# A change to a kernel

A Trainium2 kernel in raw Bass. Each change is traced through the code before it is run; then its result is given, and at the end why.

## The inputs

From the reference program:

~~~python
kernel_name = 'mk_macaron_d1_jaxref_r8_a003cd'
_drawn_inputs = setup_inputs
def setup_inputs(seed: int=0):
    np.random.seed(seed)
    _w = jnp.asarray
    def _L0_attn_setup():
        import jax, jax.numpy as jnp
        import numpy as np
        B, T = (4, 256)
        D_MODEL = 128
        N_HEADS = 8
        HEAD_DIM = 32
        KV_LRANK = 64
        def _orthogonalize_per_head(w):
            chunks = w.reshape(N_HEADS, HEAD_DIM, D_MODEL)
            def ns(m):
                A = m @ m.T
                Bm = 1.5 * jnp.eye(HEAD_DIM, dtype=m.dtype) - 0.5 * A
                return Bm @ m
            return jax.vmap(ns)(chunks).reshape(w.shape)
        key = jax.random.key(seed)
        ks = jax.random.split(key, 6)
        def lin(k, out_dim, in_dim):
            bound = 1.0 / np.sqrt(in_dim)
            return jax.random.uniform(k, (out_dim, in_dim), jnp.float32, -bound, bound)
        Wq = _orthogonalize_per_head(lin(ks[0], N_HEADS * HEAD_DIM, D_MODEL))
        return {'x': jax.random.normal(ks[1], (B, T, D_MODEL), jnp.float32), 'Wq': Wq, 'Wkv_down': lin(ks[2], KV_LRANK, D_MODEL), 'Wk_up': lin(ks[3], N_HEADS * HEAD_DIM, KV_LRANK), 'Wv_up': lin(ks[4], N_HEADS * HEAD_DIM, KV_LRANK), 'Wo': lin(ks[5], D_MODEL, N_HEADS * HEAD_DIM)}
    _L0_attn_in = _L0_attn_setup()
    def _L0_ffn_setup():
        import jax, jax.numpy as jnp
        import numpy as np
        B, S, D, H, O, E, K = (4, 256, 128, 256, 128, 8, 2)
        key = jax.random.key(seed)
        ks = jax.random.split(key, 8)
        x = jax.random.normal(ks[0], (B, S, D), dtype=jnp.float32)
        gate_w = jax.random.uniform(ks[1], (E, D), dtype=jnp.float32, minval=-1, maxval=1) * np.sqrt(6.0 / D)
        gate_b = jnp.zeros((E,), dtype=jnp.float32)
        w1 = jax.random.uniform(ks[2], (E, D, H), dtype=jnp.float32, minval=-1, maxval=1) * np.sqrt(6.0 / D)
        b1 = jnp.zeros((E, H), dtype=jnp.float32)
        w2 = jax.random.uniform(ks[3], (E, H, O), dtype=jnp.float32, minval=-1, maxval=1) * np.sqrt(6.0 / H)
        b2 = jnp.zeros((E, O), dtype=jnp.float32)
        return {'x': x, 'gate_w': gate_w, 'gate_b': gate_b, 'w1': w1, 'b1': b1, 'w2': w2, 'b2': b2}
    _L0_ffn_in = _L0_ffn_setup()
    _d = {'L0_attn_x': _L0_attn_in['x'], 'L0_attn_Wq': _L0_attn_in['Wq'], 'L0_attn_Wkv_down': _L0_attn_in['Wkv_down'], 'L0_attn_Wk_up': _L0_attn_in['Wk_up'], 'L0_attn_Wv_up': _L0_attn_in['Wv_up'], 'L0_attn_Wo': _L0_attn_in['Wo'], 'L0_ffn_gate_w': _L0_ffn_in['gate_w'], 'L0_ffn_gate_b': _L0_ffn_in['gate_b'], 'L0_ffn_w1': _L0_ffn_in['w1'], 'L0_ffn_b1': _L0_ffn_in['b1'], 'L0_ffn_w2': _L0_ffn_in['w2'], 'L0_ffn_b2': _L0_ffn_in['b2']}
    _x0 = _d['L0_attn_x']
    _d['L0_attn_x'] = jax.random.normal(jax.random.fold_in(jax.random.key(seed), 1), (16, 512, 128), dtype=_x0.dtype)
    del _x0
    return _d
def setup_inputs(seed=0):
    import zlib
    import numpy as np
    out = dict(_drawn_inputs(seed))
    spreads = {'L0_ffn_gate_b': (0.0, 0.1), 'L0_ffn_b1': (0.0, 0.1), 'L0_ffn_b2': (0.0, 0.1)}
    factors = {'L0_attn_Wq': 4.04, 'L0_attn_Wk_up': 3.886}
    for name, (base, spread) in spreads.items():
        noise = np.random.default_rng([zlib.crc32(name.encode()), seed]).standard_normal(out[name].shape)
        drawn = base * np.exp(spread * noise) if base else spread * noise
        out[name] = jnp.asarray(drawn.astype(out[name].dtype))
    for name, factor in factors.items():
        out[name] = (out[name] * factor).astype(out[name].dtype)
    return out
~~~

## The kernel

This version passes the check below. Parts that the changes do not touch are left out, as marked.

~~~python
from contextlib import ExitStack
import concourse.bass as bass
from concourse import mybir
from concourse.alu_op_type import AluOpType as ALU
F32 = mybir.dt.float32
F32R = mybir.dt.float32r
I32 = mybir.dt.int32
ACT = mybir.ActivationFunctionType
AX = mybir.AxisListType
P = 128
EPS = 1e-5
RSQRT_MAGIC = 0x5F3759DF
NEWTON_STEPS = 3
EXPERTS, UNITS = 8, 16
TILES, HEADS, GROUP = 4, 8, 4
GROUPS = HEADS // GROUP
LAG = 3
def turn_steps(t, batches):
    slots = [[] for _ in range(2 * UNITS)]
    def put(slot, stage, batch, name, k=0):
        if 0 <= batch < batches:
            slots[slot].append((stage, batch, name, k))
    for half, stage, b in ((0, "A", t), (UNITS, "C", t - 2)):
        for u in range(UNITS):
            if u % 2 == 0 and u // 2 + 1 < EXPERTS:
                put(half + u, stage, b, "gb", u // 2 + 1)
            put(half + u, stage, b, "h", u)
            if u >= LAG:
                put(half + u, stage, b, "y", u - LAG)
    for half, stage, b in ((UNITS, "A", t), (0, "C", t - 3)):
        for i in range(LAG):
            put(half + i, stage, b, "y", UNITS - LAG + i)
        put(half + LAG - 1, stage, b, "fix")
        put(half + 5, stage, b, "back")
    put(6, "C", t - 3, "store")
    put(UNITS + 5, "A", t + 1, "load")
    b = t - 1
    for n in range(2):
        put(2 + n, "B", b, "v", n)
    for n in range(HEADS * TILES):
        put(n // 2, "B", b, "max", n)
    put(10, "B", b, "mrow", 0)
    put(UNITS + 2, "B", b, "mrow", 1)
    for n in range(HEADS * TILES):
        put(UNITS + n // 2, "B", b, "s", n)
    late = [(3, "pv", 0), (5, "pv", 1), (7, "pv", 2), (9, "pv", 3), (12, "sum", 0), (13, "pv", 4), (14, "pv", 5),
            (15, "pv", 6), (17, "pv", 7), (21, "sum", 1), (23, "wo", 0), (24, "back", 0)]
    for g, start in enumerate((5, 15)):
        for kt in range(1, TILES):
            late += [(start + 2 * (kt - 1) + j // 2, "add", (g * TILES + kt) * GROUP + j) for j in range(GROUP)]
    for at, name, k in late:
        if at < UNITS:
            put(UNITS + at, "B", b, name, k)
        else:
            put(at - UNITS, "B", b - 1, name, k)
    for at, stage, b in ((8, "C", t - 2), (UNITS + 8, "A", t + 1)):
        put(at, stage, b, "norm")
        put(at + 2, stage, b, "xT")
        put(at + 4, stage, b, "logits")
        put(at + 6, stage, b, "gT")
        put(at + 7, stage, b, "gb", 0)
    put(UNITS + 6, "B", t, "norm")
    put(UNITS + 8, "B", t, "xT")
    put(UNITS + 9, "B", t, "q", 0)
    put(UNITS + 10, "B", t, "k", 0)
    put(UNITS + 15, "B", t, "q", 1)
    put(0, "B", t - 1, "k", 1)
    return [step for slot in slots for step in slot]
def start_steps():
    return [("A", 0, n, 0) for n in ("load", "norm", "xT", "logits", "gT", "gb")]
ADDS = {
    "d_full": {"xT": 1, "logits": 2, "gT": 1, "h": 1, "back": 1, "q": 1, "k": 1, "max": 1, "mrow": 1, "sum": 1},
    "a_full": {"gb": 1, "v": 1, "s": 1, "wo": 1},
    "xn_done": {"norm": 1},
    "lg_done": {"logits": 1},
    "ex_done": {"logits": 1},
    "g_done": {"logits": 1},
    "hh_done": {"h": 1},
    "hl_done": {"h": 1},
    "y_used": {"y": 1},
    "y_full": {"fix": 1},
    "yT_done": {"fix": 1},
    "q_stacked": {"q": 16 * 3 * GROUP},
    "k_stacked": {"k": 16 * 3 * GROUP},
    "m_stacked": {"mrow": 32},
    "p_used": {"pv": 1},
    "p_added": {"add": 1},
    "o_read": {"sum": 1},
    "o_done": {"sum": 1},
    "x_in": {"load": 16},
    "x_out": {"store": 16},
}
ADDS["d_done"] = ADDS["d_full"]
ADDS["a_done"] = ADDS["a_full"]
def macaron_kernel(nc, x, wq, wkv_down, wk_up, wv_up, wo, gate_w, gate_b, w1, b1, w2, b2, out):
    BATCHES, TOKENS, D = x.shape
    HID = w1.shape[2]
    RANK = wkv_down.shape[0]
    HD = wq.shape[0]
    DH = HD // HEADS
    SCALE = float(DH) ** -0.5
    assert D == P and TOKENS == TILES * P and HID == 2 * P and HD == GROUPS * P and w1.shape[0] == EXPERTS
    STACK = 3 * DH
    KROWS = STACK + 2
    GROWS = 72
    D_RING, A_RING, X_RING = 3, 3, 4
    H_RING, GB_RING, P_RING = 4, 4, TILES
    FIRST_LOOPED, LAST_LOOPED = 3, BATCHES - 2
    LOOPS = LAST_LOOPED - FIRST_LOOPED + 1
    turns = [turn_steps(t, BATCHES) for t in range(BATCHES + 3)]
    before = start_steps() + [st for t in range(FIRST_LOOPED) for st in turns[t]]
    body = turns[FIRST_LOOPED]
    after = [st for t in range(LAST_LOOPED + 1, BATCHES + 3) for st in turns[t]]
    per_body = {sem: sum(adds.get(st[2], 0) for st in body) for sem, adds in ADDS.items()}
    assert per_body["d_full"] % D_RING == 0 and per_body["a_full"] % A_RING == 0
    counts = {}
    for sem, adds in ADDS.items():
        n = 0
        for st in start_steps() + [st for steps in turns for st in steps]:
            n += adds.get(st[2], 0)
            if st[2] in adds:
                counts[sem, st] = n
    with ExitStack() as ctx:
        def sb(name, shape, dt=F32):
            return ctx.enter_context(nc.sbuf_tensor(name, shape, dt))
        def sem(name):
            return ctx.enter_context(nc.semaphore(name))
        X = sb("X", [P, X_RING, TILES, D])
        w1h, w1l = sb("w1h", [P, EXPERTS * HID], F32R), sb("w1l", [P, EXPERTS * HID], F32R)
        w2h, w2l = sb("w2h", [P, UNITS, D], F32R), sb("w2l", [P, UNITS, D], F32R)
        wqkv_h, wqkv_l = sb("wqkv_h", [P, 3, HD], F32R), sb("wqkv_l", [P, 3, HD], F32R)
        wo_h, wo_l = sb("wo_h", [P, GROUPS, D], F32R), sb("wo_l", [P, GROUPS, D], F32R)
        gw_h, gw_l = sb("gw_h", [P, EXPERTS], F32R), sb("gw_l", [P, EXPERTS], F32R)
        neg_b1 = sb("neg_b1", [P, UNITS])
        b1_masked = sb("b1_masked", [P, UNITS, EXPERTS])
# ... lines 136 to 152 left out
        gT = {s: sb("gT" + s, [GROWS, TOKENS], F32R) for s in "AC"}
        gb = sb("gb", [P, GB_RING, TOKENS])
        hg = sb("hg", [P, H_RING, TOKENS])
        hh, hl = sb("hh", [P, H_RING, TOKENS], F32R), sb("hl", [P, H_RING, TOKENS], F32R)
        yT, yT_B = sb("yT", [P, TOKENS]), sb("yT_B", [P, TOKENS])
        nat_h, nat_l = sb("nat_h", [P, 2, TOKENS], F32R), sb("nat_l", [P, 2, TOKENS], F32R)
        qs, ks = sb("qs", [KROWS, HEADS, TOKENS], F32R), sb("ks", [KROWS, HEADS, TOKENS], F32R)
        V = sb("V", [P, TILES, HD])
        neg_m = sb("neg_m", [P, TILES, HEADS])
        mrow_h, mrow_l = sb("mrow_h", [GROUP, TOKENS], F32R), sb("mrow_l", [GROUP, TOKENS], F32R)
        probs = sb("probs", [P, P_RING, GROUP, TOKENS])
        rden, o_n = sb("rden", [P, TOKENS]), sb("o_n", [P, TOKENS])
        o_h, o_l = sb("o_h", [P, GROUPS, TOKENS], F32R), sb("o_l", [P, GROUPS, TOKENS], F32R)
        pick_f = hg[0:GROWS, 0:2, :].rearrange("p a n -> p (a n)").rearrange("p (e n) -> p e n", e=EXPERTS)
        up_T = hg[0:RANK, 2, :]
        w1_raw = probs[:, 0, :, :].rearrange("p a n -> p (a n)")
        w2_raw = probs[:, 1, :, :].rearrange("p a n -> p (a n)").rearrange("p (u d) -> p u d", u=UNITS)
        wq_raw = probs[:, 2, 0, 0:GROUPS * D].rearrange("p (g d) -> p g d", g=GROUPS)
        wo_raw = probs[:, 2, 0, 256:256 + HD]
        wk_raw = probs[:, 2, 1, 0:GROUPS * RANK].rearrange("p (g r) -> p g r", g=GROUPS)
# ... lines 173 to 176 left out
        dve_ring = [ctx.enter_context(nc.psum_tensor(f"dve_ring{i}", [P, TOKENS], F32)) for i in range(D_RING)]
        act_ring = [ctx.enter_context(nc.psum_tensor(f"act_ring{i}", [P, TOKENS], F32)) for i in range(A_RING)]
        y_bank = ctx.enter_context(nc.psum_tensor("y_bank", [P, TOKENS], F32))
        o_bank = ctx.enter_context(nc.psum_tensor("o_bank", [P, TOKENS], F32))
        S = {name: sem(name) for name in ADDS}
        d_full, d_done, a_full, a_done = S["d_full"], S["d_done"], S["a_full"], S["a_done"]
        weights_in = sem("weights_in")
        consts_made = sem("consts_made")
        setup_pe = sem("setup_pe")
        setup_dve = sem("setup_dve")
        link = sem("link")
        pool_link = sem("pool_link")
        class At:
            def __init__(self, step, turn):
                self.stage, _, self.name, self.k = self.step = step
                self.turn = turn
                self.batch = step[1] if turn is None else turn + step[1]
            def count(self, name, step=None, k=None, back=0, batch=0, stage=None):
                def key(turn):
                    return (name, (stage or self.stage, self.step[1] + batch + turn, step or self.name,
                                   self.k if k is None else k))
                if self.turn is None:
                    return counts.get(key(0), 0) - back
                n = counts[key(0)] - back
                assert all(counts[key(i)] - back == n + i * per_body[name] for i in range(LOOPS)), (name, self.step)
                return n + self.turn * per_body[name]
            def bank(self, name, ring):
                return (counts[name, self.step] - ADDS[name][self.name]) % ring
        def x_place(eng, at):
            return at.batch % X_RING if at.turn is None else eng.snap(at.batch % X_RING)
        def wait(eng, semaphore, value):
            if isinstance(value, int) and value <= 0:
                return
            eng.wait_ge(semaphore, value)
        def walk(eng, does):
            for step in before:
                if step[2] in does:
                    does[step[2]](At(step, None))
            with eng.Fori(0, LOOPS) as turn:
                for step in body:
                    if step[2] in does:
                        does[step[2]](At(step, turn))
            for step in after:
                if step[2] in does:
                    does[step[2]](At(step, None))
        block = ctx.enter_context(nc.Block())
        @block.sync
        def _(sp):
            x_v = x.rearrange("b (p n) d -> b p n d", n=TILES)
            out_v = out.rearrange("b (p n) d -> b p n d", n=TILES)
            for dst, src in (
                (wq_raw, wq.rearrange("(g p) d -> p g d", p=P)), (wo_raw, wo),
                (wk_raw, wk_up.rearrange("(g p) r -> p g r", p=P)),
                (wv_raw, wv_up.rearrange("(g p) r -> p g r", p=P)),
                (down_raw, wkv_down), (gw_raw, gate_w),
                (b1_raw, b1.rearrange("e (h p) -> (e h) p", p=P)),
                (w2_raw, w2.rearrange("e (h p) d -> p (e h) d", p=P)),
                (w1_raw.rearrange("p (e h) -> p e h", e=EXPERTS), w1.rearrange("e p h -> p e h")),
                (b2_sb[:], b2),
            ) + tuple((gate_bias[:, n, :], gate_b.partition_broadcast(P)) for n in range(TILES)):
                sp.dma_start(dst, src).then_inc(weights_in, 16)
            def load(at):
                place = x_place(sp, at)
                if at.turn is None:
                    wait(sp, S["xn_done"], at.count("xn_done", "norm", batch=-1))
                wait(sp, S["x_out"], at.count("x_out", "store", stage="C", batch=-X_RING))
                sp.dma_start(X[:, place, :, :], x_v[at.batch]).then_inc(S["x_in"], 16)
            def qk(at):
                sp.wait_ge(d_done, at.count("d_done"))
                kind, g = "qk".index(at.name), at.k
                stack = (qs, ks)[kind]
                halves = ((nat_h, nat_h, nat_l), (nat_h, nat_l, nat_h))[kind]
                for j in range(GROUP):
                    for r, half in enumerate(halves):
                        sp.dma_start(stack[r * DH:(r + 1) * DH, g * GROUP + j, :].bitcast(F32),
                                     half[j * DH:(j + 1) * DH, kind, :].bitcast(F32)).then_inc(S[at.name + "_stacked"], 16)
            def mrow(at):
                sp.wait_ge(d_done, at.count("d_done"))
                for r, row in enumerate((mrow_h, mrow_l)):
                    sp.dma_start(qs[STACK + r:STACK + r + 1, at.k * GROUP:(at.k + 1) * GROUP, :].rearrange("p h n -> p (h n)")
                                 .bitcast(F32), row[:].bitcast(F32)).then_inc(S["m_stacked"], 16)
            def store(at):
                place = x_place(sp, at)
                sp.wait_ge(d_done, at.count("d_done", "back", 0))
                sp.dma_start(out_v[at.batch], X[:, place, :, :]).then_inc(S["x_out"], 16)
            walk(sp, {"load": load, "q": qk, "k": qk, "mrow": mrow, "store": store})
            sp.wait_ge(S["x_out"], 16 * BATCHES)
        WEIGHT_DMAS = 10 + TILES
        @block.gpsimd
        def _(pool):
            pool.memset(ident[:], 0.0).then_inc(pool_link, 1)
            pool.memset(pick_f, 0.0).then_inc(pool_link, 1)
            pool.memset(ones[:], 1.0)
            for e in range(EXPERTS):
                pool.memset(first_wins[:, :, e:e + 1], float(EXPERTS - e))
            pool.wait_ge(pool_link, 2)
            pool.affine_select(out=ident[:], in_=ident[:], compare_op=ALU.not_equal, fill=1.0, base=0,
                               pattern=[[-1, P]], channel_multiplier=1)
            pool.affine_select(out=pick_f, in_=pick_f, compare_op=ALU.not_equal, fill=1.0, base=0,
                               pattern=[[-1, EXPERTS], [0, P]], channel_multiplier=1).then_inc(pool_link, 1)
            pool.wait_ge(pool_link, 3)
            pool.affine_select(out=pick_f, in_=pick_f, compare_op=ALU.not_equal, fill=1.0, base=-64,
                               pattern=[[-1, EXPERTS], [0, P]], channel_multiplier=1).then_inc(consts_made, 1)
            def h(at):
                slot = at.k % H_RING
                pool.wait_ge(S["hh_done"], at.count("hh_done"))
                pool.tensor_tensor(hl[:, slot, :], hg[:, slot, :], hh[:, slot, :].bitcast(F32),
                                   ALU.subtract).then_inc(S["hl_done"], 1)
            def add(at):
                m, j = divmod(at.k, GROUP)
                kt = m % TILES
                pool.wait_ge(S["p_used"], at.count("p_used", "pv", m))
                if kt > 1:
                    pool.wait_ge(S["p_added"], at.count("p_added", "add", at.k - GROUP))
                pool.tensor_tensor(probs[:, kt, j, :], probs[:, kt - 1, j, :], probs[:, kt, j, :],
                                   ALU.add).then_inc(S["p_added"], 1)
            walk(pool, {"h": h, "add": add})
        @block.scalar
        def _(act):
            def logits(at):
                act.wait_ge(S["lg_done"], at.count("lg_done"))
                act.activation(ex[:], lg[:], ACT.Exp).then_inc(S["ex_done"], 1)
            def gb_(at):
                act.wait_ge(a_full, at.count("a_full"))
                act.activation(gb[:, at.k % GB_RING, :], act_ring[at.bank("a_full", A_RING)][:],
                               ACT.Copy).then_inc(a_done, 1)
            def h(at):
                slot = at.k % H_RING
                act.wait_ge(d_done, at.count("d_done"))
                wait(act, S["y_used"], at.count("y_used", "y", at.k, back=H_RING))
                act.activation(hh[:, slot, :], hg[:, slot, :], ACT.Copy).then_inc(S["hh_done"], 1)
            def fix(at):
                act.wait_ge(S["y_full"], at.count("y_full"))
                act.activation(yT[:], y_bank[:], ACT.Copy).then_inc(S["yT_done"], 1)
            def v(at):
                act.wait_ge(a_full, at.count("a_full"))
                act.activation(V[:, 2 * at.k:2 * at.k + 2, :].rearrange("p n d -> p (n d)"),
                               act_ring[at.bank("a_full", A_RING)][:], ACT.Copy).then_inc(a_done, 1)
            def s_(at):
                m, j = divmod(at.k, GROUP)
                g, kt = divmod(m, TILES)
                act.wait_ge(a_full, at.count("a_full"))
                if j == 0:
                    last_group = {"k": GROUPS - 1, "batch": -1} if g == 0 else {"k": g - 1}
                    if kt < TILES - 1:
                        last_group["k"] = (last_group["k"] * TILES + kt + 2) * GROUP - 1
                        wait(act, S["p_added"], at.count("p_added", "add", **last_group))
                    else:
                        wait(act, d_full, at.count("d_full", "sum", **last_group))
                act.activation(probs[:, m % P_RING, j, :], act_ring[at.bank("a_full", A_RING)][:],
                               ACT.Exp, scale=SCALE).then_inc(a_done, 1)
            def wo_(at):
                act.wait_ge(a_full, at.count("a_full"))
                act.activation(yT_B[:], act_ring[at.bank("a_full", A_RING)][:], ACT.Copy).then_inc(a_done, 1)
            act.wait_ge(weights_in, 16 * WEIGHT_DMAS)
            walk(act, {"logits": logits, "gb": gb_, "h": h, "fix": fix, "v": v, "s": s_, "wo": wo_})
        @block.vector
        def _(dve):
            V_ = nc.vector
            steps_linked = {"norm": 5 + 3 * NEWTON_STEPS, "logits": 16, "gT": 1, "xT": 1, "mrow": 1, "sum": 1, "q": 1, "k": 1}
            per_turn = sum(steps_linked.get(st[2], 0) for st in body)
            linked = {"n": 0, "turn": None}
            def chain(ins):
                linked["n"] += 1
                ins.then_inc(link, 1)
                n, turn = linked["n"], linked["turn"]
                dve.wait_ge(link, n if turn is None else n + turn * per_turn)
            def split_done(hi, lo, src):
                chain(V_.tensor_copy(hi, src))
                return V_.tensor_tensor(lo, src, hi.bitcast(F32), ALU.subtract)
# ... lines 347 to 350 left out
            V_.memset(ks[STACK:KROWS, :, :].bitcast(F32), 1.0)
            dve.wait_ge(weights_in, 16 * WEIGHT_DMAS)
            split_done(w1h[:], w1l[:], w1_raw)
            split_done(w2h[:], w2l[:], w2_raw)
            dve.wait_ge(consts_made, 1)
            V_.tensor_copy(pick[:], pick_f)
            dve.wait_ge(setup_pe, 1)
            split_done(wqkv_h[:, 0, :], wqkv_l[:, 0, :], dve_ring[0][:, 0:HD])
            split_done(wo_h[:].rearrange("p g d -> p (g d)"), wo_l[:].rearrange("p g d -> p (g d)"),
# ... lines 360 to 401 left out
            def ring(at):
                dve.wait_ge(d_full, at.count("d_full"))
                return dve_ring[at.bank("d_full", D_RING)]
# ... lines 405 to 433 left out
            def gT_(at):
# ... lines 435 to 438 left out
                V_.tensor_tensor(rows[64:64 + EXPERTS, :], bank[0:EXPERTS, :], rows[0:EXPERTS, :].bitcast(F32),
                                 ALU.subtract).then_inc(d_done, 1)
            def h(at):
                wait(dve, S["hl_done"], at.count("hl_done", back=H_RING))
                if at.k % 2 == 0:
                    dve.wait_ge(a_done, at.count("a_done", "gb", at.k // 2))
                V_.scalar_tensor_tensor(out=hg[:, at.k % H_RING, :], in0=ring(at)[:], scalar=neg_b1[:, at.k:at.k + 1],
                                        in1=gb[:, (at.k // 2) % GB_RING, :], op0=ALU.max, op1=ALU.mult).then_inc(d_done, 1)
            def back(at):
                xb = X[:, x_place(dve, at), :, :].rearrange("p n d -> p (n d)")
                V_.tensor_tensor(xb, ring(at)[:], xb, ALU.add).then_inc(d_done, 1)
            def qk(at):
                slot, stacked = "qk".index(at.name), at.name + "_stacked"
                wait(dve, S[stacked], at.count(stacked, back=ADDS[stacked][at.name]))
                split_done(nat_h[:, slot, :], nat_l[:, slot, :], ring(at)[:]).then_inc(d_done, 1)
            def max_(at):
                head, n = divmod(at.k, TILES)
                V_.tensor_reduce(neg_m[:, n, head:head + 1], ring(at)[:], AX.X, ALU.max, negate=True).then_inc(d_done, 1)
            def mrow(at):
                bank = ring(at)
                wait(dve, S["m_stacked"], at.count("m_stacked", back=32))
                split_done(mrow_h[:], mrow_l[:], bank[0:GROUP, :]).then_inc(d_done, 1)
            def sum_(at):
                g = at.k
                V_.reciprocal(rden[:], ring(at)[:]).then_inc(d_done, 1)
                dve.wait_ge(d_done, at.count("d_done"))
                V_.tensor_tensor(o_n[:], o_bank[:], rden[:], ALU.mult).then_inc(S["o_read"], 1)
                dve.wait_ge(S["o_read"], at.count("o_read", "sum", g))
                chain(V_.tensor_copy(o_h[:, g, :], o_n[:]))
                V_.tensor_tensor(o_l[:, g, :], o_n[:], o_h[:, g, :].bitcast(F32), ALU.subtract).then_inc(S["o_done"], 1)
            does = {"norm": norm, "xT": xT, "logits": logits, "gT": gT_, "h": h, "back": back, "q": qk, "k": qk,
                    "max": max_, "mrow": mrow, "sum": sum_}
            for step in before:
                if step[2] in does:
                    does[step[2]](At(step, None))
# ... lines 474 to 485 left out
        def _(pe):
            def product3(dst, wh, wl, mh, ml, start=True, stop=True):
                pe_mm(dst, wh, mh, start=start, stop=False)
                pe_mm(dst, wl, mh, start=False, stop=False)
                return pe_mm(dst, wh, ml, start=False, stop=stop)
            def pe_mm(dst, w, m, start=True, stop=True):
                return nc.tensor.matmul(dst, w, m, start=start, stop=stop)
# ... lines 493 to 500 left out
            nc.tensor.transpose(dve_ring[2][:, EXPERTS:EXPERTS + UNITS], b1_raw,
                                ident[0:UNITS, 0:UNITS]).then_inc(setup_pe, 1)
            pe.wait_ge(setup_dve, 1)
            pe_mm(act_ring[0][:], down_raw, up_T)
            for u in range(UNITS):
                last = pe_mm(act_ring[1][0:EXPERTS, 0:D], b1_masked[:, u, :], w2_raw[:, u, :],
                             start=(u == 0), stop=(u == UNITS - 1))
            last.then_inc(setup_pe, 1)
            pe.wait_ge(setup_dve, 2)
            def ring_d(at):
                wait(pe, d_done, at.count("d_done", back=D_RING + ADDS["d_full"][at.name] - 1))
                return dve_ring[at.bank("d_full", D_RING)]
            def ring_a(at):
                wait(pe, a_done, at.count("a_done", back=A_RING))
                return act_ring[at.bank("a_full", A_RING)]
            def tokens(n):
                return slice(n * P, (n + 1) * P)
            def xT(at):
                bank = ring_d(at)
                pe.wait_ge(S["xn_done"], at.count("xn_done", "norm", 0))
# ... lines 521 to 523 left out
            def logits(at):
                bank = ring_d(at)
                pe.wait_ge(d_done, at.count("d_done", "xT", 0))
                for n in range(TILES):
                    last = product3(bank[:, n * EXPERTS:(n + 1) * EXPERTS], xT_h[at.stage][:, tokens(n)], xT_l[at.stage][:, tokens(n)],
                                    gw_h[:], gw_l[:])
                last.then_inc(d_full, 2)
# ... lines 531 to 536 left out
            def gb_(at):
                bank = ring_a(at)
                if at.k == 0:
                    pe.wait_ge(d_done, at.count("d_done", "gT", 0))
                pe_mm(bank[:], pick[:, at.k, :], gT[at.stage][:]).then_inc(a_full, 1)
            def h(at):
                product3(ring_d(at)[:], w1h[:, at.k * P:(at.k + 1) * P], w1l[:, at.k * P:(at.k + 1) * P],
                         xT_h[at.stage][:], xT_l[at.stage][:]).then_inc(d_full, 1)
            def y(at):
                slot = at.k % H_RING
                pe.wait_ge(S["hl_done"], at.count("hl_done", "h"))
                if at.k == 0:
                    wait(pe, S["yT_done"], at.count("yT_done", "fix", 0, back=1))
                product3(y_bank[:], w2h[:, at.k, :], w2l[:, at.k, :], hh[:, slot, :], hl[:, slot, :],
                         start=at.k == 0, stop=False).then_inc(S["y_used"], 1)
            def fix(at):
                pe_mm(y_bank[:], corr[:], gT[at.stage][:], start=False, stop=True).then_inc(S["y_full"], 1)
            def back(at):
                bank = ring_d(at)
                if at.stage == "B":
# ... lines 557 to 560 left out
                    last = nc.tensor.transpose(bank[:, tokens(n)], (yT_B if at.stage == "B" else yT)[:, tokens(n)], ident[:])
# ... lines 562 to 582 left out
            def mrow(at):
                bank = ring_d(at)
                pe.wait_ge(d_done, at.count("d_done", "max", (at.k + 1) * GROUP * TILES - 1))
                for n in range(TILES):
                    last = nc.tensor.transpose(bank[0:GROUP, tokens(n)], neg_m[:, n, at.k * GROUP:(at.k + 1) * GROUP],
                                               ident[:])
                last.then_inc(d_full, 1)
            def s_(at):
                m, j = divmod(at.k, GROUP)
                g, kt = divmod(m, TILES)
                bank = ring_a(at)
                if kt == 0 and j == 0:
                    pe.wait_ge(S["m_stacked"], at.count("m_stacked", "mrow", g))
                head = g * GROUP + j
                pe_mm(bank[:], ks[:, head, tokens(kt)], qs[:, head, :]).then_inc(a_full, 1)
            def pv(at):
                g, kt = divmod(at.k, TILES)
                pe.wait_ge(a_done, at.count("a_done", "s", at.k * GROUP + GROUP - 1))
                if kt == 0:
                    wait(pe, S["o_read"], at.count("o_read", "sum", g, back=1))
                for j in range(GROUP):
                    head = g * GROUP + j
                    last = nc.tensor.matmul(o_bank[j * DH:(j + 1) * DH, :], V[:, kt, head * DH:(head + 1) * DH],
                                            probs[:, at.k % P_RING, j, :], start=kt == 0, stop=kt == TILES - 1)
                last.then_inc(S["p_used"], 1)
            def sum_(at):
                bank = ring_d(at)
                pe.wait_ge(S["p_added"], at.count("p_added", "add", (at.k + 1) * TILES * GROUP - 1))
                for j in range(GROUP):
                    last = nc.tensor.matmul(bank[j * DH:(j + 1) * DH, :], ones[:], probs[:, TILES - 1, j, :], start=True, stop=True)
                last.then_inc(d_full, 1)
            def wo_(at):
                bank = ring_a(at)
                pe.wait_ge(S["o_done"], at.count("o_done", "sum", GROUPS - 1))
                for g in range(GROUPS):
                    last = product3(bank[:], wo_h[:, g, :], wo_l[:, g, :], o_h[:, g, :], o_l[:, g, :],
                                    start=g == 0, stop=g == GROUPS - 1)
                last.then_inc(a_full, 1)
            walk(pe, {"xT": xT, "logits": logits, "gT": gT_, "gb": gb_, "h": h, "y": y, "fix": fix, "back": back,
                      "q": qk, "k": qk, "v": v, "max": max_, "mrow": mrow, "s": s_, "pv": pv, "sum": sum_, "wo": wo_})
_INS = ['L0_attn_x', 'L0_attn_Wq', 'L0_attn_Wkv_down', 'L0_attn_Wk_up', 'L0_attn_Wv_up', 'L0_attn_Wo',
        'L0_ffn_gate_w', 'L0_ffn_gate_b', 'L0_ffn_w1', 'L0_ffn_b1', 'L0_ffn_w2', 'L0_ffn_b2']
def kernel(**inputs):
# ... lines 626 to 631 left out
    for name in _INS:
        a = _np.ascontiguousarray(inputs[name])
        arrays[f"in_{name}_dram"] = a
        args.append(nc.dram_tensor(f"in_{name}_dram", a.shape, _mybir.dt.from_np(a.dtype), kind="ExternalInput").ap())
    shape = inputs['L0_attn_x'].shape
    args.append(nc.dram_tensor("out_0_dram", shape, _mybir.dt.float32, kind="ExternalOutput").ap())
# ... lines 638 to 641 left out
~~~

## The check

Each version is built for the chip and then run in the instruction-level simulator with its race detector on. The run must end, and the outputs must be finite and agree with the reference within bounds. A version can fail by a data race, a semaphore race, a deadlock, NaN or inf, wrong values, a read of memory that it has not written, or a refusal by the build. The simulator fills memory that was never written with NaN and refuses most reads of bytes that still belong to an earlier tile. The race detector takes semaphore waits and drains, with what follows from them, as order. Queue order serves between TensorE's matmuls and transposes, except in the row-tile case below; on another engine it does not order a compute instruction's write after an earlier compute instruction's read, whatever the distance. It also counts as data races, when nothing orders them, two engines on one PSUM bank and 32-partition quadrant, reads included; two matmuls from different row tiles of one tiling mode into one bank and quadrant; and two Pool instructions in which different Q7 cores both read or both write the same 16 partitions, the cores being counted from each operand's start partition. A wait on an engine's compute instruction covers its earlier compute instructions. Most reads of SBUF or PSUM bytes last written under another tensor's name are refused, padding included.

## Change 1, to the kernel above

~~~diff
--- before.py
+++ after.py
@@ -14,69 +14,62 @@
 EXPERTS, UNITS = 8, 16
 TILES, HEADS, GROUP = 4, 8, 4
 GROUPS = HEADS // GROUP
+READY = 8
+PACE = 0.62
 LAG = 3
+def batch_steps():
+    steps = []
+    def ffn(stage, start):
+        first = start - READY
+        steps.extend([(first, stage, "norm", 0), (first + 2, stage, "xT", 0), (first + 4, stage, "logits", 0),
+                      (first + 6, stage, "gT", 0), (first + 7, stage, "gb", 0)])
+        for u in range(UNITS):
+            if u % 2 == 1:
+                steps.append((start + u - 1.1, stage, "gb", (u + 1) // 2)) if u < UNITS - 1 else None
+            steps.append((start + u, stage, "h", u))
+            steps.append((start + u + LAG + 0.1, stage, "y", u))
+        end = start + UNITS + LAG - 1
+        steps.extend([(end + 0.2, stage, "fix", 0), (end + 3, stage, "back", 0)])
+    ffn("A", 0)
+    steps.append((-READY - 3, "A", "load", 0))
+    b = 2 * UNITS
+    steps.extend([(b - 10, "B", "norm", 0), (b - 8, "B", "xT", 0), (b - 7, "B", "q", 0), (b - 6, "B", "k", 0),
+                  (b + 2, "B", "v", 0), (b + 3, "B", "v", 1), (b + 5, "B", "q", 1), (b + 6, "B", "k", 1)])
+    for g in range(GROUPS):
+        start = b + g * 10.4
+        for n in range(GROUP * TILES):
+            steps.append((start + n * PACE, "B", "max", g * GROUP * TILES + n))
+        start += GROUP * TILES * PACE
+        steps.append((start, "B", "mrow", g))
+        start += 1.4
+        for kt in range(TILES):
+            for j in range(GROUP):
+                steps.append((start + (kt * GROUP + j) * PACE, "B", "s", (g * TILES + kt) * GROUP + j))
+            done = start + (kt + 1) * GROUP * PACE + 1
+            steps.append((done, "B", "pv", g * TILES + kt))
+            if kt:
+                for j in range(GROUP):
+                    steps.append((done + (j + 1) * PACE, "B", "add", (g * TILES + kt) * GROUP + j))
+        done += 3
+        steps.extend([(done, "B", "sum", g), (done + 1, "B", "onorm", g), (done + 1.1, "B", "oh", g)])
+    steps.extend([(done + 2, "B", "wo", 0), (done + 3, "B", "back", 0)])
+    ffn("C", 5 * UNITS)
+    steps.append((6 * UNITS + LAG + 3, "C", "store", 0))
+    return steps
 def turn_steps(t, batches):
-    slots = [[] for _ in range(2 * UNITS)]
-    def put(slot, stage, batch, name, k=0):
-        if 0 <= batch < batches:
-            slots[slot].append((stage, batch, name, k))
-    for half, stage, b in ((0, "A", t), (UNITS, "C", t - 2)):
-        for u in range(UNITS):
-            if u % 2 == 0 and u // 2 + 1 < EXPERTS:
-                put(half + u, stage, b, "gb", u // 2 + 1)
-            put(half + u, stage, b, "h", u)
-            if u >= LAG:
-                put(half + u, stage, b, "y", u - LAG)
-    for half, stage, b in ((UNITS, "A", t), (0, "C", t - 3)):
-        for i in range(LAG):
-            put(half + i, stage, b, "y", UNITS - LAG + i)
-        put(half + LAG - 1, stage, b, "fix")
-        put(half + 5, stage, b, "back")
-    put(6, "C", t - 3, "store")
-    put(UNITS + 5, "A", t + 1, "load")
-    b = t - 1
-    for n in range(2):
-        put(2 + n, "B", b, "v", n)
-    for n in range(HEADS * TILES):
-        put(n // 2, "B", b, "max", n)
-    put(10, "B", b, "mrow", 0)
-    put(UNITS + 2, "B", b, "mrow", 1)
-    for n in range(HEADS * TILES):
-        put(UNITS + n // 2, "B", b, "s", n)
-    late = [(3, "pv", 0), (5, "pv", 1), (7, "pv", 2), (9, "pv", 3), (12, "sum", 0), (13, "pv", 4), (14, "pv", 5),
-            (15, "pv", 6), (17, "pv", 7), (21, "sum", 1), (23, "wo", 0), (24, "back", 0)]
-    for g, start in enumerate((5, 15)):
-        for kt in range(1, TILES):
-            late += [(start + 2 * (kt - 1) + j // 2, "add", (g * TILES + kt) * GROUP + j) for j in range(GROUP)]
-    for at, name, k in late:
-        if at < UNITS:
-            put(UNITS + at, "B", b, name, k)
-        else:
-            put(at - UNITS, "B", b - 1, name, k)
-    for at, stage, b in ((8, "C", t - 2), (UNITS + 8, "A", t + 1)):
-        put(at, stage, b, "norm")
-        put(at + 2, stage, b, "xT")
-        put(at + 4, stage, b, "logits")
-        put(at + 6, stage, b, "gT")
-        put(at + 7, stage, b, "gb", 0)
-    put(UNITS + 6, "B", t, "norm")
-    put(UNITS + 8, "B", t, "xT")
-    put(UNITS + 9, "B", t, "q", 0)
-    put(UNITS + 10, "B", t, "k", 0)
-    put(UNITS + 15, "B", t, "q", 1)
-    put(0, "B", t - 1, "k", 1)
-    return [step for slot in slots for step in slot]
-def start_steps():
-    return [("A", 0, n, 0) for n in ("load", "norm", "xT", "logits", "gT", "gb")]
+    found = []
+    for order, (slot, stage, name, k) in enumerate(batch_steps()):
+        later, place = divmod(slot, 2 * UNITS)
+        if 0 <= t - int(later) < batches:
+            found.append((place, order, (stage, t - int(later), name, k)))
+    return [step for _, _, step in sorted(found)]
 ADDS = {
-    "d_full": {"xT": 1, "logits": 2, "gT": 1, "h": 1, "back": 1, "q": 1, "k": 1, "max": 1, "mrow": 1, "sum": 1},
-    "a_full": {"gb": 1, "v": 1, "s": 1, "wo": 1},
+    "d_full": {"xT": 1, "logits": 2, "gT": 1, "h": 1, "back": 1, "q": 1, "k": 1, "max": 1, "mrow": 2},
+    "a_full": {"gb": 1, "v": 1, "s": 1, "wo": 2, "sum": 1},
     "xn_done": {"norm": 1},
     "lg_done": {"logits": 1},
     "ex_done": {"logits": 1},
     "g_done": {"logits": 1},
-    "hh_done": {"h": 1},
-    "hl_done": {"h": 1},
     "y_used": {"y": 1},
     "y_full": {"fix": 1},
     "yT_done": {"fix": 1},
@@ -85,8 +78,10 @@
     "m_stacked": {"mrow": 32},
     "p_used": {"pv": 1},
     "p_added": {"add": 1},
-    "o_read": {"sum": 1},
-    "o_done": {"sum": 1},
+    "r0_done": {"sum": 1},
+    "o_read": {"onorm": 1},
+    "oh_done": {"oh": 1},
+    "o_done": {"oh": 1},
     "x_in": {"load": 16},
     "x_out": {"store": 16},
 }
@@ -104,11 +99,11 @@
     KROWS = STACK + 2
     GROWS = 72
     D_RING, A_RING, X_RING = 3, 3, 4
-    H_RING, GB_RING, P_RING = 4, 4, TILES
+    H_RING, GB_RING, P_RING = 8, 4, TILES
     FIRST_LOOPED, LAST_LOOPED = 3, BATCHES - 2
     LOOPS = LAST_LOOPED - FIRST_LOOPED + 1
-    turns = [turn_steps(t, BATCHES) for t in range(BATCHES + 3)]
-    before = start_steps() + [st for t in range(FIRST_LOOPED) for st in turns[t]]
+    turns = {t: turn_steps(t, BATCHES) for t in range(-1, BATCHES + 3)}
+    before = [st for t in range(-1, FIRST_LOOPED) for st in turns[t]]
     body = turns[FIRST_LOOPED]
     after = [st for t in range(LAST_LOOPED + 1, BATCHES + 3) for st in turns[t]]
     per_body = {sem: sum(adds.get(st[2], 0) for st in body) for sem, adds in ADDS.items()}
@@ -116,7 +111,7 @@
     counts = {}
     for sem, adds in ADDS.items():
         n = 0
-        for st in start_steps() + [st for steps in turns for st in steps]:
+        for st in before + [st for t in range(FIRST_LOOPED, BATCHES + 3) for st in turns[t]]:
             n += adds.get(st[2], 0)
             if st[2] in adds:
                 counts[sem, st] = n
@@ -127,7 +122,7 @@
             return ctx.enter_context(nc.semaphore(name))
         X = sb("X", [P, X_RING, TILES, D])
         w1h, w1l = sb("w1h", [P, EXPERTS * HID], F32R), sb("w1l", [P, EXPERTS * HID], F32R)
-        w2h, w2l = sb("w2h", [P, UNITS, D], F32R), sb("w2l", [P, UNITS, D], F32R)
+        w2_sb = sb("w2_sb", [P, UNITS, D])
         wqkv_h, wqkv_l = sb("wqkv_h", [P, 3, HD], F32R), sb("wqkv_l", [P, 3, HD], F32R)
         wo_h, wo_l = sb("wo_h", [P, GROUPS, D], F32R), sb("wo_l", [P, GROUPS, D], F32R)
         gw_h, gw_l = sb("gw_h", [P, EXPERTS], F32R), sb("gw_l", [P, EXPERTS], F32R)
@@ -153,7 +148,6 @@
         gT = {s: sb("gT" + s, [GROWS, TOKENS], F32R) for s in "AC"}
         gb = sb("gb", [P, GB_RING, TOKENS])
         hg = sb("hg", [P, H_RING, TOKENS])
-        hh, hl = sb("hh", [P, H_RING, TOKENS], F32R), sb("hl", [P, H_RING, TOKENS], F32R)
         yT, yT_B = sb("yT", [P, TOKENS]), sb("yT_B", [P, TOKENS])
         nat_h, nat_l = sb("nat_h", [P, 2, TOKENS], F32R), sb("nat_l", [P, 2, TOKENS], F32R)
         qs, ks = sb("qs", [KROWS, HEADS, TOKENS], F32R), sb("ks", [KROWS, HEADS, TOKENS], F32R)
@@ -166,7 +160,6 @@
         pick_f = hg[0:GROWS, 0:2, :].rearrange("p a n -> p (a n)").rearrange("p (e n) -> p e n", e=EXPERTS)
         up_T = hg[0:RANK, 2, :]
         w1_raw = probs[:, 0, :, :].rearrange("p a n -> p (a n)")
-        w2_raw = probs[:, 1, :, :].rearrange("p a n -> p (a n)").rearrange("p (u d) -> p u d", u=UNITS)
         wq_raw = probs[:, 2, 0, 0:GROUPS * D].rearrange("p (g d) -> p g d", g=GROUPS)
         wo_raw = probs[:, 2, 0, 256:256 + HD]
         wk_raw = probs[:, 2, 1, 0:GROUPS * RANK].rearrange("p (g r) -> p g r", g=GROUPS)
@@ -186,6 +179,7 @@
         setup_dve = sem("setup_dve")
         link = sem("link")
         pool_link = sem("pool_link")
+        act_link = sem("act_link")
         class At:
             def __init__(self, step, turn):
                 self.stage, _, self.name, self.k = self.step = step
@@ -230,7 +224,7 @@
                 (wv_raw, wv_up.rearrange("(g p) r -> p g r", p=P)),
                 (down_raw, wkv_down), (gw_raw, gate_w),
                 (b1_raw, b1.rearrange("e (h p) -> (e h) p", p=P)),
-                (w2_raw, w2.rearrange("e (h p) d -> p (e h) d", p=P)),
+                (w2_sb[:], w2.rearrange("e (h p) d -> p (e h) d", p=P)),
                 (w1_raw.rearrange("p (e h) -> p e h", e=EXPERTS), w1.rearrange("e p h -> p e h")),
                 (b2_sb[:], b2),
             ) + tuple((gate_bias[:, n, :], gate_b.partition_broadcast(P)) for n in range(TILES)):
@@ -277,11 +271,6 @@
             pool.wait_ge(pool_link, 3)
             pool.affine_select(out=pick_f, in_=pick_f, compare_op=ALU.not_equal, fill=1.0, base=-64,
                                pattern=[[-1, EXPERTS], [0, P]], channel_multiplier=1).then_inc(consts_made, 1)
-            def h(at):
-                slot = at.k % H_RING
-                pool.wait_ge(S["hh_done"], at.count("hh_done"))
-                pool.tensor_tensor(hl[:, slot, :], hg[:, slot, :], hh[:, slot, :].bitcast(F32),
-                                   ALU.subtract).then_inc(S["hl_done"], 1)
             def add(at):
                 m, j = divmod(at.k, GROUP)
                 kt = m % TILES
@@ -290,21 +279,19 @@
                     pool.wait_ge(S["p_added"], at.count("p_added", "add", at.k - GROUP))
                 pool.tensor_tensor(probs[:, kt, j, :], probs[:, kt - 1, j, :], probs[:, kt, j, :],
                                    ALU.add).then_inc(S["p_added"], 1)
-            walk(pool, {"h": h, "add": add})
+            walk(pool, {"add": add})
         @block.scalar
         def _(act):
             def logits(at):
                 act.wait_ge(S["lg_done"], at.count("lg_done"))
                 act.activation(ex[:], lg[:], ACT.Exp).then_inc(S["ex_done"], 1)
+            def gated(at):
+                return at.count("y_used", "y", 2 * at.k + 1, back=2 * GB_RING)
             def gb_(at):
                 act.wait_ge(a_full, at.count("a_full"))
+                wait(act, S["y_used"], gated(at))
                 act.activation(gb[:, at.k % GB_RING, :], act_ring[at.bank("a_full", A_RING)][:],
                                ACT.Copy).then_inc(a_done, 1)
-            def h(at):
-                slot = at.k % H_RING
-                act.wait_ge(d_done, at.count("d_done"))
-                wait(act, S["y_used"], at.count("y_used", "y", at.k, back=H_RING))
-                act.activation(hh[:, slot, :], hg[:, slot, :], ACT.Copy).then_inc(S["hh_done"], 1)
             def fix(at):
                 act.wait_ge(S["y_full"], at.count("y_full"))
                 act.activation(yT[:], y_bank[:], ACT.Copy).then_inc(S["yT_done"], 1)
@@ -322,18 +309,30 @@
                         last_group["k"] = (last_group["k"] * TILES + kt + 2) * GROUP - 1
                         wait(act, S["p_added"], at.count("p_added", "add", **last_group))
                     else:
-                        wait(act, d_full, at.count("d_full", "sum", **last_group))
+                        wait(act, a_full, at.count("a_full", "sum", **last_group))
                 act.activation(probs[:, m % P_RING, j, :], act_ring[at.bank("a_full", A_RING)][:],
                                ACT.Exp, scale=SCALE).then_inc(a_done, 1)
             def wo_(at):
                 act.wait_ge(a_full, at.count("a_full"))
-                act.activation(yT_B[:], act_ring[at.bank("a_full", A_RING)][:], ACT.Copy).then_inc(a_done, 1)
-            act.wait_ge(weights_in, 16 * WEIGHT_DMAS)
-            walk(act, {"logits": logits, "gb": gb_, "h": h, "fix": fix, "v": v, "s": s_, "wo": wo_})
+                act.activation(yT_B[:], act_ring[at.bank("a_full", A_RING)][:], ACT.Copy).then_inc(a_done, 2)
+            def sum_(at):
+                act.wait_ge(a_full, at.count("a_full"))
+                wait(act, S["o_done"], at.count("o_done", "oh", back=1))
+                bank = act_ring[at.bank("a_full", A_RING)]
+                act.activation(rden[:], bank[:], ACT.Ln).then_inc(act_link, 1)
+                act.activation(o_n[:], bank[:], ACT.Copy).then_inc(a_done, 1)
+                act.wait_ge(act_link, at.batch * GROUPS + at.k + 1)
+                act.activation(rden[:], rden[:], ACT.Exp, scale=-1.0).then_inc(S["r0_done"], 1)
+            def oh(at):
+                act.wait_ge(S["o_read"], at.count("o_read", "onorm"))
+                act.activation(o_h[:, at.k, :], o_n[:], ACT.Copy).then_inc(S["oh_done"], 1)
+            act.preload_act_table_set("natural_log_exp_and_others")
+            walk(act, {"logits": logits, "gb": gb_, "fix": fix, "v": v, "s": s_, "sum": sum_,
+                       "oh": oh, "wo": wo_})
         @block.vector
         def _(dve):
             V_ = nc.vector
-            steps_linked = {"norm": 5 + 3 * NEWTON_STEPS, "logits": 16, "gT": 1, "xT": 1, "mrow": 1, "sum": 1, "q": 1, "k": 1}
+            steps_linked = {"norm": 5 + 3 * NEWTON_STEPS, "logits": 16, "gT": 1, "xT": 1, "mrow": 1, "onorm": 2, "q": 1, "k": 1}
             per_turn = sum(steps_linked.get(st[2], 0) for st in body)
             linked = {"n": 0, "turn": None}
             def chain(ins):
@@ -351,7 +350,6 @@
             V_.memset(ks[STACK:KROWS, :, :].bitcast(F32), 1.0)
             dve.wait_ge(weights_in, 16 * WEIGHT_DMAS)
             split_done(w1h[:], w1l[:], w1_raw)
-            split_done(w2h[:], w2l[:], w2_raw)
             dve.wait_ge(consts_made, 1)
             V_.tensor_copy(pick[:], pick_f)
             dve.wait_ge(setup_pe, 1)
@@ -439,7 +437,7 @@
                 V_.tensor_tensor(rows[64:64 + EXPERTS, :], bank[0:EXPERTS, :], rows[0:EXPERTS, :].bitcast(F32),
                                  ALU.subtract).then_inc(d_done, 1)
             def h(at):
-                wait(dve, S["hl_done"], at.count("hl_done", back=H_RING))
+                wait(dve, S["y_used"], at.count("y_used", "y", back=H_RING))
                 if at.k % 2 == 0:
                     dve.wait_ge(a_done, at.count("a_done", "gb", at.k // 2))
                 V_.scalar_tensor_tensor(out=hg[:, at.k % H_RING, :], in0=ring(at)[:], scalar=neg_b1[:, at.k:at.k + 1],
@@ -457,17 +455,20 @@
             def mrow(at):
                 bank = ring(at)
                 wait(dve, S["m_stacked"], at.count("m_stacked", back=32))
-                split_done(mrow_h[:], mrow_l[:], bank[0:GROUP, :]).then_inc(d_done, 1)
-            def sum_(at):
-                g = at.k
-                V_.reciprocal(rden[:], ring(at)[:]).then_inc(d_done, 1)
-                dve.wait_ge(d_done, at.count("d_done"))
-                V_.tensor_tensor(o_n[:], o_bank[:], rden[:], ALU.mult).then_inc(S["o_read"], 1)
-                dve.wait_ge(S["o_read"], at.count("o_read", "sum", g))
-                chain(V_.tensor_copy(o_h[:, g, :], o_n[:]))
-                V_.tensor_tensor(o_l[:, g, :], o_n[:], o_h[:, g, :].bitcast(F32), ALU.subtract).then_inc(S["o_done"], 1)
+                split_done(mrow_h[:], mrow_l[:], bank[0:GROUP, :]).then_inc(d_done, 2)
+            def onorm(at):
+                dve.wait_ge(S["r0_done"], at.count("r0_done", "sum"))
+                chain(V_.tensor_tensor(o_n[:], o_n[:], rden[:], ALU.mult))
+                chain(V_.scalar_tensor_tensor(out=rden[:], in0=o_n[:], scalar=-2.0, in1=rden[:], op0=ALU.add, op1=ALU.mult))
+                dve.wait_ge(S["p_used"], at.count("p_used", "pv", (at.k + 1) * TILES - 1))
+                V_.scalar_tensor_tensor(out=o_n[:], in0=o_bank[:], scalar=-1.0, in1=rden[:], op0=ALU.mult,
+                                        op1=ALU.mult).then_inc(S["o_read"], 1)
+            def oh(at):
+                dve.wait_ge(S["oh_done"], at.count("oh_done"))
+                V_.tensor_tensor(o_l[:, at.k, :], o_n[:], o_h[:, at.k, :].bitcast(F32),
+                                 ALU.subtract).then_inc(S["o_done"], 1)
             does = {"norm": norm, "xT": xT, "logits": logits, "gT": gT_, "h": h, "back": back, "q": qk, "k": qk,
-                    "max": max_, "mrow": mrow, "sum": sum_}
+                    "max": max_, "mrow": mrow, "onorm": onorm, "oh": oh}
             for step in before:
                 if step[2] in does:
                     does[step[2]](At(step, None))
@@ -503,7 +504,7 @@
             pe.wait_ge(setup_dve, 1)
             pe_mm(act_ring[0][:], down_raw, up_T)
             for u in range(UNITS):
-                last = pe_mm(act_ring[1][0:EXPERTS, 0:D], b1_masked[:, u, :], w2_raw[:, u, :],
+                last = pe_mm(act_ring[1][0:EXPERTS, 0:D], b1_masked[:, u, :], w2_sb[:, u, :],
                              start=(u == 0), stop=(u == UNITS - 1))
             last.then_inc(setup_pe, 1)
             pe.wait_ge(setup_dve, 2)
@@ -511,7 +512,7 @@
                 wait(pe, d_done, at.count("d_done", back=D_RING + ADDS["d_full"][at.name] - 1))
                 return dve_ring[at.bank("d_full", D_RING)]
             def ring_a(at):
-                wait(pe, a_done, at.count("a_done", back=A_RING))
+                wait(pe, a_done, at.count("a_done", back=A_RING + ADDS["a_full"][at.name] - 1))
                 return act_ring[at.bank("a_full", A_RING)]
             def tokens(n):
                 return slice(n * P, (n + 1) * P)
@@ -543,12 +544,11 @@
                 product3(ring_d(at)[:], w1h[:, at.k * P:(at.k + 1) * P], w1l[:, at.k * P:(at.k + 1) * P],
                          xT_h[at.stage][:], xT_l[at.stage][:]).then_inc(d_full, 1)
             def y(at):
-                slot = at.k % H_RING
-                pe.wait_ge(S["hl_done"], at.count("hl_done", "h"))
+                pe.wait_ge(d_done, at.count("d_done", "h"))
                 if at.k == 0:
                     wait(pe, S["yT_done"], at.count("yT_done", "fix", 0, back=1))
-                product3(y_bank[:], w2h[:, at.k, :], w2l[:, at.k, :], hh[:, slot, :], hl[:, slot, :],
-                         start=at.k == 0, stop=False).then_inc(S["y_used"], 1)
+                pe_mm(y_bank[:], w2_sb[:, at.k, :], hg[:, at.k % H_RING, :], start=at.k == 0,
+                      stop=False).then_inc(S["y_used"], 1)
             def fix(at):
                 pe_mm(y_bank[:], corr[:], gT[at.stage][:], start=False, stop=True).then_inc(S["y_full"], 1)
             def back(at):
@@ -586,7 +586,7 @@
                 for n in range(TILES):
                     last = nc.tensor.transpose(bank[0:GROUP, tokens(n)], neg_m[:, n, at.k * GROUP:(at.k + 1) * GROUP],
                                                ident[:])
-                last.then_inc(d_full, 1)
+                last.then_inc(d_full, 2)
             def s_(at):
                 m, j = divmod(at.k, GROUP)
                 g, kt = divmod(m, TILES)
@@ -599,25 +599,25 @@
                 g, kt = divmod(at.k, TILES)
                 pe.wait_ge(a_done, at.count("a_done", "s", at.k * GROUP + GROUP - 1))
                 if kt == 0:
-                    wait(pe, S["o_read"], at.count("o_read", "sum", g, back=1))
+                    wait(pe, S["o_read"], at.count("o_read", "onorm", g, back=1))
                 for j in range(GROUP):
                     head = g * GROUP + j
                     last = nc.tensor.matmul(o_bank[j * DH:(j + 1) * DH, :], V[:, kt, head * DH:(head + 1) * DH],
                                             probs[:, at.k % P_RING, j, :], start=kt == 0, stop=kt == TILES - 1)
                 last.then_inc(S["p_used"], 1)
             def sum_(at):
-                bank = ring_d(at)
+                bank = ring_a(at)
                 pe.wait_ge(S["p_added"], at.count("p_added", "add", (at.k + 1) * TILES * GROUP - 1))
                 for j in range(GROUP):
                     last = nc.tensor.matmul(bank[j * DH:(j + 1) * DH, :], ones[:], probs[:, TILES - 1, j, :], start=True, stop=True)
-                last.then_inc(d_full, 1)
+                last.then_inc(a_full, 1)
             def wo_(at):
                 bank = ring_a(at)
-                pe.wait_ge(S["o_done"], at.count("o_done", "sum", GROUPS - 1))
+                pe.wait_ge(S["o_done"], at.count("o_done", "oh", GROUPS - 1))
                 for g in range(GROUPS):
                     last = product3(bank[:], wo_h[:, g, :], wo_l[:, g, :], o_h[:, g, :], o_l[:, g, :],
                                     start=g == 0, stop=g == GROUPS - 1)
-                last.then_inc(a_full, 1)
+                last.then_inc(a_full, 2)
             walk(pe, {"xT": xT, "logits": logits, "gT": gT_, "gb": gb_, "h": h, "y": y, "fix": fix, "back": back,
                       "q": qk, "k": qk, "v": v, "max": max_, "mrow": mrow, "s": s_, "pv": pv, "sum": sum_, "wo": wo_})
 _INS = ['L0_attn_x', 'L0_attn_Wq', 'L0_attn_Wkv_down', 'L0_attn_Wk_up', 'L0_attn_Wv_up', 'L0_attn_Wo',
~~~

### Trace

1. Hunks in order.
- Schedule: `turn_steps` is rebuilt from float slots in `batch_steps`, sorted by place modulo 32. `start_steps` becomes turn -1.
- `ADDS`: `mrow` takes 2 of `d_full`; `sum` moves to `a_full`; `wo` takes 2. `hh_done` and `hl_done` go; `r0_done` and `oh_done` come; `o_read` moves to `onorm` and `o_done` to `oh`.
- `H_RING` 4 to 8; `turns` becomes a dict from -1.
- `w2h`/`w2l` become `w2_sb`; `hh`, `hl` and `w2_raw` go; `act_link` is added.
- Sync: w2 is loaded to `w2_sb`. Pool: `h` is dropped.
- Scalar: gb waits on `y_used`, `h` is dropped, `sum_` (Ln, Copy, Exp) and `oh` are new, the `weights_in` wait is dropped, and a table preload is added.
- Vector: `h` waits on `y_used`; `sum_` is split into `onorm` and `oh`.
- TensorE: y becomes one fp32 matmul, `sum_` uses an `act_ring` bank, and `pv` waits on `onorm`.

2. Ring arithmetic. Per body `a_full` adds gb 16, v 2, s 32, wo 2, sum 2 = 54, divisible by 3. `d_full` loses 2 for sum and gains 2 for mrow, so its remainder is unchanged. For wo starting at count n, the count after is n+2 and back is 3+1, so the wait is n-2. The bank is n%3, last used by slot n-3, released at n-2. The next user, at count n+3, waits for n, which releases slot n-1. The user after it waits for n+1, reached only by wo's increment of 2. This closes, and mrow follows the same sum.

3. The hg ring. Does h(u) overwrite a slot that TensorE still reads? `wait(dve, S["y_used"], at.count("y_used", "y", back=H_RING))` gives the y eight earlier. A's h runs at places 0..15 and y at 3.1..18.1; C's h at 16..31 and y at 19.1 onward, wrapping to 2.1. Both sequences keep one order and 16 is a multiple of 8, so the count names the previous user of the slot. y(u-8) is at u-4.9, ahead of h(u). In the other direction, y waits on `d_done` for its h. Closed.

4. The gb ring. gb(k) is at 2k-2.1 and waits for y(2k-7), at 2k-3.9, already issued. That y followed the h that read the gb slot. For k=0 of C at place 15, the wait is for A's y(9), at 12.1. Closed.

5. Weights and the dropped ScalarE wait. `w2_sb` is written by a DMA under that name. TensorE reads it after `setup_dve`, which VectorE signals in setup; the printed VectorE code waits for all of `weights_in` before its splits. ScalarE's first writes into `probs` follow `a_full`, and TensorE reaches its walk only after `pe.wait_ge(setup_dve, 2)`. The printed chain covers them.

6. New reciprocal. With r0 = exp(-ln d), `onorm` forms d·r0, then (d·r0-2)·r0, then -o times that: one Newton step, giving o/d. The two chained instructions match `"onorm": 2`. ScalarE's Exp waits on `act_link` for batch·2+k+1, exactly the number of Ln instructions. The copy's `a_done` increment covers the earlier Ln read of the bank. The next `sum_` waits for the previous `oh` through `o_done`, which protects `rden` and `o_n`. Closed.

7. Places of the B steps, with b = 32 and PACE = 0.62.
- Group 0: max from 32, mrow at 41.92, s from 43.32. pv0..pv3 are at 46.8, 49.28, 51.76, 54.24. `done += 3` puts sum0 at 57.24, onorm0 at 58.24, oh0 at 58.34.
- Group 1 starts at 42.4: mrow at 52.32, s from 53.72. pv4 is at 53.72 + 2.48 + 1 = 57.20, then 59.68, 62.16, 64.64. sum1 is at 67.64, onorm1 68.64, oh1 68.74, wo 69.64, back 70.64.
Modulo 32, pv4 is at place 25.20 and sum0 at 25.24, both in turn 1 for batch 0. The gap of 0.04 is well above float rounding, so the sort puts pv4 first.

8. Does pv4 need something that sum0 produces? pv4 has k=4, so g=1 and kt=0, and it executes `wait(pe, S["o_read"], at.count("o_read", "onorm", g, back=1))`. `o_read` gets 1 per onorm; batch 0's onorm1 has count 2, so the wait value is 2-1 = 1. It is positive and `wait` does not skip it. TensorE stops there until onorm0 has incremented `o_read`.

9. Who can raise `o_read` to 1? Only `onorm`'s last instruction on VectorE, with `.then_inc(S["o_read"], 1)`. onorm0 begins with `dve.wait_ge(S["r0_done"], at.count("r0_done", "sum"))`, value 1. `r0_done` comes only from ScalarE's `sum_`, which begins with `act.wait_ge(a_full, at.count("a_full"))`, the count including sum0. That increment is `last.then_inc(a_full, 1)` in TensorE's `sum_`, issued after pv4 on the same queue.
Could a later `a_full` increment from TensorE meet it instead? Those also sit behind pv4. Could TensorE pass the wait? The Trainium skill's tensor-engine page allows only LDWEIGHTS to be pulled ahead; matmuls start and complete in program order, so sum0 does not move past the blocked pv4.
The cycle is pv4 → onorm0 → ScalarE sum0 → TensorE sum0 → pv4.

10. Comparison with the old schedule, to check the reading: sum0 was at 12 and pv4 at 13, so sum0 came first and the same kind of wait was met. The new float slots swap them by 0.04.

11. Does another wait stop batch 0 sooner? ScalarE's s at group 1, kt=0 (53.72) waits for add 7, at 49.28 + 2.48 = 51.76; kt=1 (56.20) waits for add 11 at 54.24; kt=2 (58.68) waits for add 15 at 56.72; kt=3 (61.16) waits for sum0 at 57.24. All are placed after their producers. pv0 of batch 0 has wait value 0 and is skipped.

12. Remaining reuse. V is rewritten at 66 and 67, after pv7 at 64.64. q0 of the next batch is at 57, after group 0's s ends near 52.6; q1 is at 69, after group 1's s ends near 63. The next batch's oh0 at 90.34 follows wo at 69.64, and ScalarE's wo wait orders the `o_h` rewrite. No race shows in the printed lines. The bodies of `max_`, `norm`, `logits`, `gT_` and `back` are partly left out and do not enter the cycle.

13. Weighing. The cycle in steps 8 and 9 does not depend on timing: in turn 1, before the loop, TensorE reaches pv4 of batch 0 and waits for a value that needs its own next steps. The remaining risk is the unprinted behaviour of the table preload at build. The forecast is a hang with `o_read` at 0.

Verdict before the run: it deadlocks (chance of passing: 3 in 100).

### Result

The version deadlocked.

~~~text
DeadlockException: Deadlock detected!
simulate(): machine quiescent with 33 timeline(s) still parked — deadlock:
  core 0 I-143: parked on SemWait { wait: SyncWait { sync_type: semaphore, id: 120, ant_name: Some("d_done"), wait_mode: sem_ge_imm, wait_value: Some(87), wait_reg: None }, receive_overhead_ns: 0 }
  core 0 I-2316: parked on SemWait { wait: SyncWait { sync_type: semaphore, id: 100, ant_name: Some("d_full"), wait_mode: sem_ge_imm, wait_value: Some(86), wait_reg: None }, receive_overhead_ns: 7 }
  core 0 I-486: parked on SemWait { wait: SyncWait { sync_type: semaphore, id: 112, ant_name: Some("p_used"), wait_mode: sem_ge_imm, wait_value: Some(6), wait_reg: None }, receive_overhead_ns: 35 }
  core 0 I-5139: parked on SemWait { wait: SyncWait { sync_type: semaphore, id: 115, ant_name: Some("o_read"), wait_mode: sem_ge_imm, wait_value: Some(1), wait_reg: None }, receive_overhead_ns: 29 }
[cut]
~~~

## Trying a fix

Steps 7 to 9 found it: `o_read` at 1 is pv4's wait. VectorE's `d_full` 86 recounts to A's xT at place 26, behind pv4 on TensorE yet before onorm0 at 26.24. Thus pv4 must follow onorm0, not merely sum0; delaying only each group's first pv supplies that.

~~~diff
--- before.py
+++ after.py
@@ -47,5 +47,5 @@
                 steps.append((start + (kt * GROUP + j) * PACE, "B", "s", (g * TILES + kt) * GROUP + j))
             done = start + (kt + 1) * GROUP * PACE + 1
-            steps.append((done, "B", "pv", g * TILES + kt))
+            steps.append((done + 1.2 * (kt == 0), "B", "pv", g * TILES + kt))
             if kt:
                 for j in range(GROUP):
~~~

pv4 moves from 57.20 to 58.40, behind sum0 at 57.24 and onorm0 at 58.24, and still before pv5 at 59.68. pv0 moves to 48.00, before pv1 at 49.28. Neither uses a ring bank or crosses a turn, so counts per body stay. The adds, slot reuse and `p_used` order hold. The other printed waits name earlier steps. What remains is left-out code, and races or values that the deadlock hid; these weigh modestly. Chance of passing: 85 in 100.

The patched version passed the check.

The run confirms that putting pv4 behind onorm0 ends the deadlock; the patched version was not run on a chip. It cures the fault and gives up the earlier places of pv0 and pv4. Moving pv0, which no run tested alone, was not needed for this cycle. "Thus pv4 must follow onorm0" is too strong: with sum0 ahead of pv4, onorm0 need only precede VectorE steps that wait on TensorE work behind pv4. A smaller `done += 3`, which would place sum0 and onorm0 earlier, is another possible place to mend.

## Why change 1 failed

The rule comes from the code: a queue stops at its unmet wait, so no producer of that wait may need the same queue's later work. The tensor-engine skill page pulls only LDWEIGHTS ahead and keeps matmuls in program order, so a chip would hang too. The replaced scheduler protected these lines with sum 0 at 12 and pv 4 at 13, the normalisation being part of VectorE's `sum_`.

The trace in hindsight. The forecast was right, and steps 7 to 9 decided it. Step 11 looked only at ScalarE's waits and pv0's. It missed that VectorE parks sooner, at A's xT, so undoing the swap of sum0 and pv4 alone would not be enough: VectorE must also reach onorm0 without TensorE work from behind pv4. Step 5 rests partly on left-out setup lines for the signal on `setup_dve`. The doubt about the table preload is settled for the build, since the simulator ran this version. The pass of the patched version leaves the reuse checks of steps 2 to 6 and 12 without a reported fault in the simulator, and no second fault showed.

To carry over. When a schedule is rebuilt from computed slots, work out the sorted order on each in-order queue and check that every wait's chain of producers, through the other engines' queues as well, leads back only to earlier steps of that queue, above all where two groups share one accumulation bank.
